# A change to a kernel

A Trainium2 kernel in raw Bass. Each change is traced through the code before it is run; then its result is given, and at the end why.

## The inputs

From the reference program:

~~~python
kernel_name = 'mk_xattn_ffn_d4_seqx_r4_d3f5b5'
~~~

The reference program's inputs, by name, type and shape:

~~~text
x: float32 [16, 128, 256]
ctx_1024: float32 [16, 128, 256]
mask_BxSxS2_ff0: float32 [16, 128, 128]
L0_xattn_Wq: float32 [256, 1024]
L0_xattn_bq: float32 [1024]
L0_xattn_Wk: float32 [256, 1024]
L0_xattn_bk: float32 [1024]
L0_xattn_Wv: float32 [256, 1024]
L0_xattn_bv: float32 [1024]
L0_xattn_Wu: float32 [1024, 256]
L0_xattn_bu: float32 [256]
L0_ffn_enc_w: float32 [256, 512]
L0_ffn_enc_b: float32 [512]
L0_ffn_s2c_w: float32 [512, 64]
L0_ffn_s2c_b: float32 [64]
L0_ffn_r_w1: float32 [64, 64]
L0_ffn_r_b1: float32 [64]
L0_ffn_r_w2: float32 [64, 8]
L0_ffn_r_b2: float32 [8]
L0_ffn_e_w1: float32 [8, 64, 256]
L0_ffn_e_b1: float32 [8, 256]
L0_ffn_e_w2: float32 [8, 256, 64]
L0_ffn_e_b2: float32 [8, 64]
L0_ffn_c2s_w: float32 [64, 512]
L0_ffn_c2s_b: float32 [512]
L0_ffn_dec_w: float32 [512, 256]
L0_ffn_dec_b: float32 [256]
L0_ffn_ln_g: float32 [256]
L0_ffn_ln_b: float32 [256]
L1_xattn_Wi: float32 [256, 256]
L1_xattn_bi: float32 [256]
L1_xattn_Wg: float32 [256, 256]
L1_xattn_bg: float32 [256]
L1_xattn_A: float32 [256, 256]
L1_xattn_Bm: float32 [256, 256]
L1_xattn_Wo: float32 [256, 256]
L1_xattn_bo: float32 [256]
L1_xattn_decay: float32 [1, 16, 1]
L1_ffn_router_w: float32 [64, 256]
L1_ffn_w_gate: float32 [64, 256, 192]
L1_ffn_w_up: float32 [64, 256, 192]
L1_ffn_w_down: float32 [64, 192, 256]
L1_ffn_ws_gate_up: float32 [256, 384]
L1_ffn_ws_down: float32 [192, 256]
L2_xattn_w_igate: float32 [4, 768]
L2_xattn_b_igate: float32 [4]
L2_xattn_w_fgate: float32 [4, 768]
L2_xattn_b_fgate: float32 [4]
L2_xattn_ln_weight: float32 [256]
L2_ffn_w_gate: float32 [1024, 256]
L2_ffn_w_up: float32 [1024, 256]
L2_ffn_w_down: float32 [256, 1024]
L3_xattn_ln_g: float32 [256]
L3_xattn_ln_b: float32 [256]
L3_xattn_cln_g: float32 [256]
L3_xattn_cln_b: float32 [256]
L3_xattn_Wq: float32 [256, 1024]
L3_xattn_Wkv: float32 [256, 128]
L3_xattn_Wout: float32 [1024, 256]
L3_xattn_W1: float32 [256, 2048]
L3_xattn_W2: float32 [1024, 256]
L3_ffn_U1: float32 [256, 64]
L3_ffn_V1: float32 [64, 1024]
L3_ffn_b1: float32 [1024]
L3_ffn_U2: float32 [1024, 64]
L3_ffn_V2: float32 [64, 256]
L3_ffn_b2: float32 [256]
~~~

## The kernel

This version passes the check below. Parts that the changes do not touch are left out, as marked.

~~~python
from contextlib import ExitStack
import concourse.bass as bass
from concourse import mybir
ALU = mybir.AluOpType
ACT = mybir.ActivationFunctionType
AX = mybir.AxisListType
F32 = mybir.dt.float32
BF16 = mybir.dt.bfloat16
I32 = mybir.dt.int32
U32 = mybir.dt.uint32
P = 128
B, S, D = 16, 128, 256
KD = D // P
BC = 2
TOK = BC * S
NCH = B // BC
H, HD = 16, 64
HM = H * HD // P
FAN = 4
# ... lines 20 to 22 left out
TOPK = 8
HL, DL = 4, 64
INNER = 1024
EPS = 1e-5
LEAD = 512
LAYOUT = {
    "attn": [("wk", KD * 1024), ("wv", KD * 1024), ("bk", HM), ("bq", HM), ("bv", HM), ("wq", KD * 1024),
             ("wu", HM * D), ("bu", D)],
# ... lines 31 to 34 left out
    "rec": [("wi", KD * D), ("bi", KD), ("wg", KD * D), ("bg", KD), ("a", KD * D), ("bm", KD * D),
# ... lines 36 to 39 left out
    "mqa": [("wq", KD * 1024), ("wk", KD * P), ("wv", KD * P), ("wout", HM * D), ("w1", KD * 2 * INNER),
            ("w2", INNER // P * D), ("ln_g", KD), ("ln_b", KD), ("cln_g", KD), ("cln_b", KD)],
    "low": [("u1", KD * P), ("v1", INNER // 2), ("b1", INNER // P), ("u2", INNER // P * 64), ("v2", D), ("b2", D)],
}
CONSTS = [("tri", P), ("tokens", B), ("slot_base", NE), ("spare", B * TOPK), ("late", P)]
COLS = {stage: sum(n for _, n in parts) for stage, parts in LAYOUT.items()}
class Steps:
    def __init__(self, sem):
        self.sem, self.end, self.table, self.next = sem, LEAD, {}, 0
    def plan(self, stage, names, iterations):
        self.table[stage] = (self.end, {n: k for k, n in enumerate(names)}, len(names))
        assert len(set(names)) == len(names)
        self.end += len(names) * iterations
        self.table[stage, "end"] = self.end
    def at(self, stage, i, name, back=0):
        start, index, n = self.table[stage]
        return i * n + (start + index[name] + 1 - back * n)
    def one(self, stage, name):
        index = self.table[stage][1]
        assert index[name] == self.next % len(index), (stage, name, self.next % len(index))
        self.next = (self.next + 1) % len(index)
        return 1
    def all(self, stage):
        return self.table[stage, "end"]
SPACE = 24832
RUN = ['attn', 'spike', 'rec', 'moe', 'mlstm', 'bit', 'mqa', 'low']
# ... lines 66 to 69 left out
def block_program(nc, ins, out, ctx):
# ... lines 71 to 93 left out
    w_place = {0: sb("w_even", [P, max(COLS[s] for s in ("attn", "rec", "mqa"))]),
               1: sb("w_odd", [P, max(COLS[s] for s in ("spike", "moe", "bit"))])}
    WPLACE = {"attn": (0, 0), "spike": (1, 0), "rec": (0, 0), "moe": (0, COLS["rec"]), "mlstm": (0, COLS["rec"] + COLS["moe"]),
              "bit": (1, 0), "mqa": (0, 0), "low": (1, 0)}
    space = sb("space", [P, SPACE])
    shape_consts = sb("shape_consts", [P, sum(n for _, n in CONSTS)])
    def C(name):
        at = sum(n for k, (m, n) in enumerate(CONSTS) if k < [m for m, _ in CONSTS].index(name))
        return shape_consts[:, at:at + dict(CONSTS)[name]]
    bank = [ctx.enter_context(nc.psum_tensor(f"bank{n}", [P, 512], F32)) for n in range(8)]
# ... lines 104 to 142 left out
    def stage(name, iterations, pe, act, dve, pool):
        for s, names in ((pe_s, pe), (act_s, act), (dve_s, dve), (pool_s, pool)):
            s.plan(name, names, iterations)
# ... lines 146 to 151 left out
    def after(st, i, lane=""):
        return tuple(lambda name, back=0, s=s: (s.sem, s.at(st, i, f"{name}{lane}", back)) for s in (pe_s, act_s, dve_s, pool_s))
    def signals(steps, st, lane=""):
        return lambda name: (steps.sem, steps.one(st, f"{name}{lane}"))
    def both(names):
        parts = [n if isinstance(n, tuple) else (n,) for n in names]
        return [f"{name}{lane}" for part in parts for lane in "AB" for name in part]
    def in_turns(body):
        lanes = [body(0), body(1)]
        while lanes:
            lanes = [b for b in lanes if next(b, "end") != "end"]
# ... lines 163 to 166 left out
    LN_DVE = ["bn0", "bn1", "ag0", "ag1", "veps", "nmr"]
    def place(i, lane, chunk=None):
        if lane is None:
            return (i if chunk is None else chunk), 0, ""
        return 2 * i + lane, lane, "AB"[lane]
    def stats(st, i, lane=None, chunk=None, ahead=None):
        c, n, end = (i + ahead, 1, "X") if ahead is not None else place(i, lane, chunk)
        PE, ACTS, DVE, POOL = after(st, i, end)
        done = signals(dve_s, st, end)
        if ahead is None:
            nc.vector.wait_ge(*DVE("res1" if st == "bit" else "res"))
            nc.vector.sem_inc(held, 1)
        for b in range(BC):
            nc.vector.bn_stats(bnst[n][:, b, :], x[:, bass.ds(c * BC + b, 1), :]).then_inc(*done(f"bn{b}"))
            yield
        for b in range(BC):
            nc.vector.wait_ge(*DVE(f"bn{b}"))
            nc.vector.sem_inc(held, 1)
            nc.vector.bn_aggr(mv[n][:, b, :], bnst[n][:, b, :]).then_inc(*done(f"ag{b}"))
            yield
        nc.vector.wait_ge(*DVE("ag1"))
        nc.vector.tensor_scalar(veps[n][:], mv[n][:, :, 1], EPS, None, ALU.add).then_inc(*done("veps"))
        yield
        nc.vector.wait_ge(*POOL("rstd"))
        nc.vector.scalar_tensor_tensor(nmr[:, bass.ds(c * BC, BC)], mv[n][:, :, 0], -1.0, rstd[:, bass.ds(c * BC, BC)],
                                       ALU.mult, ALU.mult).then_inc(*done("nmr"))
        yield
    def stats_root(st, i, lane=None, chunk=None, ahead=None):
        c, n, end = (i + ahead, 1, "X") if ahead is not None else place(i, lane, chunk)
        PE, ACTS, DVE, POOL = after(st, i, end)
# ... lines 197 to 200 left out
    def prep(st, i, lane=None, chunk=None):
        c, n, end = place(i, lane, chunk)
        done = signals(act_s, st, end)
# ... lines 204 to 207 left out
    def turn_x(st, i, lane=None, dst=None):
        c, n, end = place(i, lane)
        PE, ACTS, DVE, POOL = after(st, i, end)
        dst = bank[7] if dst is None else dst
        nc.tensor.wait_ge(*ACTS("prep1"))
# ... lines 213 to 215 left out
        last.then_inc(*signals(pe_s, st, end)("xT"))
        yield
    def copy_xT(st, i, lane=None, src=None):
        c, n, end = place(i, lane)
        src = bank[7] if src is None else src
        nc.vector.wait_ge(pe_s.sem, pe_s.at(st, i, f"xT{end}"))
        nc.vector.tensor_copy(xnT[n][:].rearrange("p k t -> p (k t)"), src[:]).then_inc(*signals(dve_s, st, end)("xT"))
        yield
    def alone(steps):
        for _ in steps:
            pass
# ... lines 227 to 236 left out
    UNITS = 2 * HM // FAN * BC
    AW = weights["attn"]
    wk, wv, wq = (AW(n).rearrange("p (k m) -> p k m", k=KD) for n in ("wk", "wv", "wq"))
    wu = AW("wu").rearrange("p (k n) -> p k n", k=HM)
    qT, kT, mT = (area(n, [P, HM, TOK], at) for n, at in (("qT", 0), ("kT", 2048), ("mT", 4096)))
    v = area("v", [P, BC, H * HD], 6144)
    prob = area("prob", [P, 4, FAN, P], 8192)
    probT = area("probT", [P, 2, FAN, P], 10240)
# ... lines 245 to 259 stand in the diff
        return [a if t is None else f"{a}{t}" for slot_steps in order for a, t in slot_steps]
    LN_X = [f"{n}X" for n in LN_DVE]
# ... lines 262 to 269 stand in the diff
        def load_ctx(c):
            sp.dma_start(ctxT[0][:], ctxT_dram[:, :, bass.ds(c * TOK, TOK)]).then_inc(ctxT_loaded, 16)
        KV = 2 * KD * 1024 + 3 * HM
        sp.dma_start(w_place[0][:, 0:KV], ins["w_attn"][:, 0:KV]).then_inc(w_loaded["attn"], 16)
        load_ctx(0)
        sp.dma_start(x[:, 0:B, :], x_dram).then_inc(x_loaded, 16)
        sp.dma_start(w_place[0][:, KV:COLS["attn"]], ins["w_attn"][:, KV:]).then_inc(attn_rest_loaded, 16)
        with sp.Fori(0, NCH - 1) as i:
            sp.wait_ge(pe_s.sem, pe_s.at("attn", i, "v11"))
# ... lines 279 to 281 left out
    def attn_pe():
        pe, st = nc.tensor, "attn"
# ... lines 284 to 286 left out
        with pe.Fori(0, NCH) as i:
            PE, ACTS, DVE, POOL = after(st, i)
            done = signals(pe_s, st)
            def project(g):
# ... lines 291 to 296 left out
                else:
                    w, src = (wk, ctxT[0]) if g[0] == "k" else (wq, xnT[0])
                    for m in range(2):
                        mm = 2 * int(g[1]) + m
                        for k in range(KD):
                            last = nc.tensor.matmul(dst[:, m * TOK:(m + 1) * TOK], w[:, k, mm * P:(mm + 1) * P], src[:, k, :],
                                                    start=k == 0, stop=k == KD - 1)
                last.then_inc(*done(g))
            def project_out(b, ks, name):
                for k in ks:
                    last = nc.tensor.matmul(bank[6][:, b * D:(b + 1) * D], mT[:, k, b * P:(b + 1) * P], wu[:, k, :],
                                            start=k == 0, stop=k == HM - 1)
                last.then_inc(*done(name))
            pe.wait_ge(ctxT_loaded, i * 16 + 16)
            for g in ("k0", "k1", "v00", "v01"):
                project(g)
            pe.wait_ge(attn_rest_loaded, 16)
            pe.wait_ge(*ACTS("v11", back=1))
            alone(turn_x(st, i))
            pe.wait_ge(*DVE("xT"))
            project("q0")
            project("q1")
            for slot_steps in PORDER:
                for what, t in slot_steps:
# ... lines 321 to 326 stand in the diff
                        if what == "out0a":
                            project_out(0, range(HM // 2), what)
                        elif what == "out0":
                            project_out(0, range(HM // 2, HM), what)
                        else:
                            project(what)
                        continue
                    b, u, par = unit(t)
                    rows = slice(HD * par, HD * par + HD)
                    if what == "S":
                        if t == 0:
                            pe.wait_ge(*DVE("q1"))
                        if t == 2:
                            pe.wait_ge(*DVE("q3"))
                        if t >= 2:
                            pe.wait_ge(*ACTS(f"exp{t - 2}"))
# ... lines 343 to 346 left out
                    elif what == "T":
                        pe.wait_ge(*POOL(f"norm{t}"))
                        if t >= 2:
                            pe.wait_ge(*DVE(f"copy{t - 2}"))
                        for j in range(FAN):
                            last = nc.tensor.transpose(bank[2 + t % 2][:, j * P:(j + 1) * P], prob[:, t % 4, j, :], ident[:])
                    else:
                        pe.wait_ge(*DVE(f"copy{t}"))
# ... lines 355 to 362 left out
                    last.then_inc(*done(f"{what}{t}"))
            pe.wait_ge(*DVE("o7"))
            project_out(1, range(HM), "out1")
    def attn_act():
        act, st = nc.scalar, "attn"
        act.sem_inc(act_s.sem, LEAD)
        act.wait_ge(dve_s.sem, dve_s.all("attn_first"))
        with act.Fori(0, NCH) as i:
            PE, ACTS, DVE, POOL = after(st, i)
            done = signals(act_s, st)
            def values(g):
                act.wait_ge(*PE(g))
                b, half = int(g[1]), int(g[2])
                nc.scalar.copy(v[:, b, half * 512:(half + 1) * 512], bank[GROUP_BANK[g]][:]).then_inc(*done(g))
            act.wait_ge(*DVE("nmrX", back=1))
            act.sem_inc(held, 1)
            alone(prep(st, i))
# ... lines 380 to 385 stand in the diff
                for j in range(FAN):
# ... lines 387 to 394 stand in the diff
        alone(stats_root("attn_first", 0, ahead=0))
        with pool.Fori(0, NCH) as i:
            PE, ACTS, DVE, POOL = after(st, i)
            done = signals(pool_s, st)
            pool.wait_ge(*ACTS("prep1"))
            pool.sem_inc(held, 1)
            nc.gpsimd.tensor_tensor(x[:, bass.ds(i * BC, BC), :], x[:, bass.ds(i * BC, BC), :],
                                    AW("bu").unsqueeze(1).to_broadcast([P, BC, D]), ALU.add).then_inc(*done("bu"))
            for t in range(UNITS):
                if t == XSLOT - 1:
                    alone(stats_root(st, i, ahead=1))
                pool.wait_ge(*DVE(f"rec{t}"))
                nc.gpsimd.tensor_tensor(prob[:, t % 4], prob[:, t % 4], sm[:, 2, t % 4, :].unsqueeze(2).to_broadcast([P, FAN, P]),
                                        ALU.mult).then_inc(*done(f"norm{t}"))
            alone(stats_root(st, i))
    def attn_dve():
        dve, st = nc.vector, "attn"
# ... lines 412 to 417 left out
        alone(stats("attn_first", 0, ahead=0))
        with dve.Fori(0, NCH) as i:
# ... lines 420 to 430 left out
                                               HD ** -0.5, bq8[:, 2 * n:2 * n + 2].unsqueeze(2).to_broadcast([P, 2, TOK]),
                                               ALU.mult, ALU.add).then_inc(*done(g))
            keys("k0")
            keys("k1")
            alone(copy_xT(st, i))
            queries("q0")
# ... lines 437 to 443 stand in the diff
                        continue
                    b, u, par = unit(t)
                    if what == "max":
                        dve.wait_ge(*PE(f"S{t}"))
                        ins = nc.vector.tensor_reduce(sm[:, 0, t % 4, :], bank[t % 2][:].rearrange("p (j s) -> p j s", j=FAN),
                                                      AX.X, ALU.max, negate=True)
                    elif what == "rec":
                        dve.wait_ge(*ACTS(f"exp{t}"))
                        ins = nc.vector.reciprocal(sm[:, 2, t % 4, :], sm[:, 1, t % 4, :])
                    elif what == "copy":
                        dve.wait_ge(*PE(f"T{t}"))
                        ins = nc.vector.tensor_copy(probT[:, t % 2].rearrange("p j s -> p (j s)"), bank[2 + t % 2][:])
                    else:
                        dve.wait_ge(*PE(f"PV{t}"))
# ... lines 458 to 460 left out
                    ins.then_inc(*done(f"{what}{t}"))
            dve.wait_ge(*PE("out1"))
            dve.wait_ge(*POOL("bu"))
            nc.vector.tensor_tensor(x[:, bass.ds(i * BC, BC), :], bank[6][:].rearrange("p (b d) -> p b d", b=BC),
                                    x[:, bass.ds(i * BC, BC), :], ALU.add).then_inc(*done("res"))
            alone(stats(st, i))
# ... lines 467 to 496 left out
    stage("spike", NCH // 2,
          pe=both(["xT", "e0", "e1", "s2c", "rh", "lg"] + [(f"h{n}0", f"h{n}1") for n in range(EP)]
          + ["eo0", "eo1", "mT", "c0", "c1", "dec"]),
          act=both(["prep0", "prep1", "e0", "e1", "rh", "w"] + [f"h{n}" for n in range(EP)] + ["c0", "c1", "dec"]),
          dve=both(["xT", "s2c", "lg", "mx0", "mx1", "ix0", "ix1", "ixf", "gap", "h0"]
          + ["p00", "p01", "p10", "p11", "comb"] + ["h1", "h2", "h3"]
          + ["a0", "m0", "r0", "a1", "m1", "r1", "mT", "dadd", "dbn0", "dbn1", "dag0", "dag1", "dveps", "dn0", "dn1", "res"] + LN_DVE),
# ... lines 504 to 506 left out
    def spike_pe():
        pe, st = nc.tensor, "spike"
        others_done(pe, "attn")
        pe.wait_ge(w_loaded[st], 16)
        with pe.Fori(0, NCH // 2) as i:
            def chunk(lane):
# ... lines 513 to 516 left out
                pe.wait_ge(*DVE("xT"))
# ... lines 518 to 582 left out
        act, st = nc.scalar, "spike"
# ... lines 584 to 624 left out
        pool, st = nc.gpsimd, "spike"
# ... lines 626 to 645 left out
    def spike_dve():
        dve, st = nc.vector, "spike"
# ... lines 648 to 650 left out
        with dve.Fori(0, NCH // 2) as i:
            def chunk(lane):
# ... lines 653 to 664 left out
                dve.wait_ge(*PE("xT"))
                nc.vector.tensor_copy(xnT[lane][:].rearrange("p k t -> p (k t)"), bk[0][:]).then_inc(*done("xT"))
# ... lines 667 to 738 left out
                nc.vector.tensor_tensor(x[:, bass.ds(c * BC, BC), :], decn[lane][:], x[:, bass.ds(c * BC, BC), :], ALU.add).then_inc(*done("res"))
                yield
                yield from stats(st, i, lane)
            in_turns(chunk)
    RW = weights["rec"]
    wi, wg1, wa, wbm, wo1 = (RW(n).rearrange("p (k m) -> p k m", k=KD) for n in ("wi", "wg", "a", "bm", "wo"))
    gate = area("gate", [P, KD, S, B], 0)
    drive = area("drive", [P, KD, S, B], 4096)
    state = area("state", [P, KD, S, B], 8192)
# ... lines 748 to 760 left out
    stage("rec_in", NCH // 2, pe=both(["xT", "inp", "gate", "drive"]),
          act=both(["prep0", "prep1", "inp", "gate", "drive"]),
          dve=both(["c2"] + [f"r{c}" for c in CH] + ["xT", "ret", "gc", "cin"]), pool=[])
    stage("rec_0", 1, pe=["t0"], act=["t0"], dve=["z0"], pool=[])
    stage("rec_loop", (S - 2) // 2, pe=["t0", "t1"], act=["t0", "t1"], dve=["z0", "z1"], pool=[])
    stage("rec_9", 1, pe=["t0"], act=["t0"], dve=["z0"], pool=[])
    stage("rec", NCH, pe=["out"], act=["sT"], dve=["res"] + LN_DVE, pool=["bo", "rstd"])
# ... lines 768 to 773 left out
        st = "rec_in"
# ... lines 775 to 782 left out
    def rec_pe():
        pe, st = nc.tensor, "rec_in"
        others_done(pe, "spike")
        pe.wait_ge(w_loaded["rec"], 16)
        with pe.Fori(0, NCH // 2) as i:
            def chunk(lane):
# ... lines 789 to 792 left out
                for n, (w, src, what) in enumerate(((wi, ret[lane], "inp"), (wg1, inp[lane], "gate"))):
# ... lines 794 to 798 left out
                    last.then_inc(*done(what))
# ... lines 800 to 826 left out
        done = signals(pe_s, "rec_loop")
# ... lines 828 to 837 left out
        done = signals(pe_s, "rec")
        with pe.Fori(0, NCH) as i:
            PE, ACTS, DVE, POOL = after("rec", i)
            pe.wait_ge(*ACTS("sT"))
            pe.wait_ge(*DVE("res", back=1))
# ... lines 843 to 847 left out
    def rec_act():
        act, st = nc.scalar, "rec_in"
        others_done(act, "spike")
        act.wait_ge(w_loaded["rec"], 16)
# ... lines 852 to 884 left out
        done = signals(act_s, "rec_loop")
# ... lines 886 to 892 left out
        done = signals(act_s, "rec")
# ... lines 894 to 902 left out
    def rec_dve():
        dve, st = nc.vector, "rec_in"
        others_done(dve, "spike")
        dve.wait_ge(w_loaded["rec"], 16)
        with dve.Fori(0, NCH // 2) as i:
            def chunk(lane):
# ... lines 909 to 921 left out
                dve.wait_ge(*PE("xT"))
                nc.vector.tensor_copy(xnT[lane][:].rearrange("p k t -> p (k t)"), bk[0][:]).then_inc(*done("xT"))
                yield
                dve.wait_ge(*DVE("xT"))
# ... lines 926 to 939 left out
        done = signals(dve_s, "rec_loop")
# ... lines 941 to 948 left out
        done = signals(dve_s, "rec")
        with dve.Fori(0, NCH) as i:
# ... lines 951 to 953 left out
            nc.vector.tensor_tensor(x[:, bass.ds(i * BC, BC), :], bank[3][:].rearrange("p (b d) -> p b d", b=BC),
                                    x[:, bass.ds(i * BC, BC), :], ALU.add).then_inc(*done("res"))
            alone(stats("rec", i))
    def rec_pool():
        pool = nc.gpsimd
        others_done(pool, "spike")
        pool.wait_ge(w_loaded["rec"], 16)
        pool.wait_ge(act_s.sem, act_s.all("rec_in"))
        done = signals(pool_s, "rec")
# ... lines 963 to 974 left out
    MOE_LANE = 3014
# ... lines 976 to 991 left out
    slot = [area(f"slot{n}", [P, BC, TOPK], M0 + 1558 + n * MOE_LANE).bitcast(I32) for n in range(2)]
# ... lines 993 to 1015 left out
    added, acc_read = ([sem(f"{n}_{u}") for u in range(2)] for n in ("routed_rows_added", "routed_sum_read"))
# ... lines 1017 to 1034 left out
    def moe_sp():
# ... lines 1036 to 1038 left out
        sp.dma_start(xn_rows[B * S:B * S + P, :], zrow[:]).then_inc(rows_set, 16)
# ... lines 1040 to 1043 left out
        st = "moe_in"
        with sp.Fori(0, NCH // 2) as i:
            def chunk(lane):
                c = 2 * i + lane
                PE, ACTS, DVE, POOL = after(st, i, "AB"[lane])
                sp.wait_ge(*ACTS("prep1"))
# ... lines 1050 to 1067 left out
        with sp.Fori(0, NCH // 2) as i:
            for lane in range(2):
                sp.wait_ge(dve_s.sem, dve_s.at("moe", i, f"res{"AB"[lane]}", back=1))
# ... lines 1071 to 1073 left out
    def moe_pe():
        pe, st = nc.tensor, "moe_in"
# ... lines 1076 to 1078 left out
        with pe.Fori(0, NCH // 2) as i:
            def chunk(lane):
# ... lines 1081 to 1084 left out
                pe.wait_ge(*DVE("xT"))
# ... lines 1086 to 1099 left out
                for b in range(BC):
                    parts = [(tri_b, pickb[lane][:, b, :]), (ones_b, seen[:])] + [(ones_b, pickb[lane][:, 0, :])] * b
# ... lines 1102 to 1130 left out
        done = signals(pe_s, "moe_ex")
# ... lines 1132 to 1157 left out
        act, st = nc.scalar, "moe_in"
# ... lines 1159 to 1182 left out
        done = signals(act_s, "moe_ex")
# ... lines 1184 to 1260 left out
    def moe_dve():
        dve, st = nc.vector, "moe_in"
# ... lines 1263 to 1270 left out
        with dve.Fori(0, NCH // 2) as i:
            def chunk(lane):
# ... lines 1273 to 1276 left out
                dve.wait_ge(*PE("xT"))
                nc.vector.tensor_copy(xnT[lane][:].rearrange("p k t -> p (k t)"), bk[0][:]).then_inc(*done("xT"))
# ... lines 1279 to 1310 left out
                nc.vector.reciprocal(den1[lane][:, 1, :], den1[lane][:, 0, :]).then_inc(*done("rec"))
                yield
                dve.wait_ge(*DVE("rec"))
# ... lines 1314 to 1342 left out
                nc.vector.tensor_scalar(slot[lane][:], spill[lane][:], float(NSLOT), None, ALU.add).then_inc(*done("slot"))
# ... lines 1344 to 1371 left out
        done = signals(dve_s, "moe_ex")
# ... lines 1373 to 1383 left out
        with dve.Fori(0, NCH // 2) as i:
            def chunk(lane):
# ... lines 1386 to 1392 left out
                nc.vector.tensor_tensor(x[:, bass.ds(c * BC, BC), :], acc_in[lane][:, 1], x[:, bass.ds(c * BC, BC), :], ALU.add).then_inc(*done("res"))
# ... lines 1394 to 1400 left out
    MLSTM_LANE = 5600
# ... lines 1402 to 1414 left out
    cT = [area(f"cT{n}", [P, 2, BC * HL // 2, P], 4256 + n * MLSTM_LANE) for n in range(2)]
# ... lines 1416 to 1425 left out
        sp, st = nc.sync, "mlstm"
# ... lines 1427 to 1440 left out
    def mlstm_pe():
        pe, st = nc.tensor, "mlstm"
# ... lines 1443 to 1445 left out
        with pe.Fori(0, NCH // 2) as i:
            def chunk(lane):
# ... lines 1448 to 1453 left out
                pe.wait_ge(*DVE("xT"))
# ... lines 1455 to 1498 left out
        act, st = nc.scalar, "mlstm"
# ... lines 1500 to 1524 left out
        pool, st = nc.gpsimd, "mlstm"
# ... lines 1526 to 1541 left out
    def mlstm_dve():
        dve, st = nc.vector, "mlstm"
# ... lines 1544 to 1554 left out
        with dve.Fori(0, NCH // 2) as i:
            def chunk(lane):
# ... lines 1557 to 1560 left out
                dve.wait_ge(*PE("xT"))
                V.tensor_copy(xnT[lane][:].rearrange("p k t -> p (k t)"), bk[0][:]).then_inc(*done("xT"))
# ... lines 1563 to 1608 left out
                for par in range(2):
                    V.scalar_tensor_tensor(cT[lane][:, par].rearrange("p c s -> p (c s)"), bk[2 + par][:], DL ** -0.5,
                                           decayT[lane][:, par].rearrange("p c s -> p (c s)"), ALU.mult, ALU.mult).then_inc(*done(f"cT{par}"))
# ... lines 1612 to 1656 left out
                V.tensor_tensor(x[:, bass.ds(c * BC, BC), :], hce[lane][:], x[:, bass.ds(c * BC, BC), :], ALU.add).then_inc(*done("res"))
                yield
                yield from stats(st, i, lane)
# ... lines 1660 to 1662 left out
    KI = INNER // P
    NB_W = ("wg", "wu", "wd")
    QAT = EX0 + 3200
    wq_b = {n: area(f"q_{n}", [P, KD * INNER], QAT + k * 1024, BF16) for k, n in enumerate(NB_W)}
    wgq, wuq = (wq_b[n].rearrange("p (k f) -> p k f", k=KD) for n in ("wg", "wu"))
    wdq = wq_b["wd"].rearrange("p (k d) -> p k d", k=KI)
# ... lines 1669 to 1681 left out
    hqT = [area(f"hqT{n}", [P, BC, KI, P], 7168 + n * BIT_LANE, BF16) for n in range(2)]
    am, qs, qi, am2, qs2, qi2, sc_g, sc_u, sc_d = (
        [area(f"b{k}_{n}", [P, BC], 8192 + 2 * k + n * BIT_LANE) for n in range(2)] for k in range(9))
    bit_sum, bit_ready = sem("weight_magnitudes_summed"), sem("weights_quantised")
    HU = [(b, hh) for b in range(BC) for hh in range(2)]
    stage("bit", NCH // 2, pe=both(["xqT", "n0", "n1", "n2", "n3", "hT0", "hT1", "out0", "out1"]),
          act=both(["prep0", "prep1", "n0", "n1", "n2", "n3"]),
          dve=both(["am", "amc", "rq", "qs", "qi", "scg", "scu", "r0", "r1", "q", "xqT", "n0", "n1", "am20", "amc20", "rq20", "qs20",
                    "n2", "n3", "am21", "amc21", "rq21", "qs21", "qi20", "r20", "q20", "scd0", "hT0", "qi21", "r21", "q21", "scd1",
                    "hT1", "res0", "res1"] + LN_DVE),
# ... lines 1692 to 1698 left out
    def bit_pe():
        pe, st = nc.tensor, "bit"
        others_done(pe, "mlstm")
        pe.wait_ge(bit_ready, 1)
        with pe.Fori(0, NCH // 2) as i:
            def chunk(lane):
# ... lines 1705 to 1714 left out
                for n, (b, hh) in enumerate(HU):
# ... lines 1716 to 1723 left out
                for b in range(BC):
                    pe.wait_ge(*DVE(f"q2{b}"))
                    for k in range(KI):
# ... lines 1727 to 1729 left out
                for b in range(BC):
                    pe.wait_ge(*DVE(f"hT{b}"))
                    for k in range(KI):
                        last = nc.tensor.matmul(bk[3][:, b * D:(b + 1) * D], hqT[lane][:, b, k, :], wdq[:, k, :], start=k == 0, stop=k == KI - 1)
# ... lines 1734 to 1736 left out
    def bit_act():
        act, st = nc.scalar, "bit"
        others_done(act, "mlstm")
        with act.Fori(0, NCH // 2) as i:
            def chunk(lane):
# ... lines 1742 to 1745 left out
                for n, (b, hh) in enumerate(HU):
# ... lines 1747 to 1754 left out
        pool, st = nc.gpsimd, "bit"
# ... lines 1756 to 1762 left out
    def quantise_dve():
        dve, V = nc.vector, nc.vector
        dve.wait_ge(w_loaded["bit"], 16)
        for n, name in enumerate(NB_W):
# ... lines 1767 to 1774 left out
        for n, name in enumerate(NB_W):
# ... lines 1776 to 1783 left out
    def bit_dve():
        dve, st = nc.vector, "bit"
        V = nc.vector
        others_done(dve, "mlstm")
        with dve.Fori(0, NCH // 2) as i:
            def chunk(lane):
# ... lines 1790 to 1793 left out
                dve.wait_ge(*ACTS("prep1"))
# ... lines 1795 to 1848 left out
                for b in range(BC):
# ... lines 1850 to 1855 left out
                    V.tensor_scalar(hqb[lane][:, b, :], hr[lane][:, b, :], ROUND, 127.0, ALU.subtract, ALU.min).then_inc(*done(f"q2{b}"))
# ... lines 1857 to 1863 left out
                dve.wait_ge(*PE("out1"))
                for b in range(BC):
                    V.scalar_tensor_tensor(x[:, bass.ds(c * BC + b, 1), :], bk[3][:, b * D:(b + 1) * D], sc_d[lane][:, b:b + 1],
                                           x[:, bass.ds(c * BC + b, 1), :], ALU.mult, ALU.add).then_inc(*done(f"res{b}"))
                    yield
                yield from stats(st, i, lane)
# ... lines 1870 to 1874 left out
    QW = weights["mqa"]
    q_w = QW("wq").rearrange("p (k m) -> p k m", k=KD)
    k_w, v_w = (QW(n).rearrange("p (k m) -> p k m", k=KD) for n in ("wk", "wv"))
    wout = QW("wout").rearrange("p (k n) -> p k n", k=HM)
    w1 = QW("w1").rearrange("p (k f) -> p k f", k=KD)
    w2 = QW("w2").rearrange("p (k n) -> p k n", k=KI)
    q4 = area("q4", [P, HM, TOK], 0)
    m4 = area("m4", [P, HM, TOK], 2048)
    ff = area("ff", [P, KI, TOK], 4096)
# ... lines 1884 to 1889 left out
    ctx4 = area("ctx4", [P, BC, D], 10880)
    cn4 = area("cn4", [P, BC, D], 11392)
    cnT = area("cnT", [P, KD, TOK], 11904)
    th = area("th", [P, 2, TOK], 12416)
    gated4 = area("gated4", [P, 2, TOK], 12996)
    sm4 = area("sm4", [P, 3, 4, FAN], 12928)
    cbn = area("cbn", [P, BC, 6], 12976)
# ... lines 1897 to 1908 stand in the diff
        for t, steps4 in enumerate(DORDER4):
            dve_slots += [f"{a}{n}" for a, n in steps4] + CTX_DVE * (t == 1 and bool(ahead)) + ["cn0", "cn1"] * (t == 4 and bool(ahead))
        act_slots = [f"{a}{t}" for t in range(UNITS) for a in ("exp", "th")]
        if ahead:
            act_slots[10:10] = ["prep0", "prep1"]
# ... lines 1914 to 1920 stand in the diff
        with eng.Fori(0, NCH - 1) as i:
            chunk("mqa", i, i, True)
        chunk("mqa_last", 0, NCH - 1, False)
    def chunk_before(steps, c, name):
        return steps.sem, steps.at("mqa", c, name, back=1)
    def mqa_sp():
        sp = nc.sync
# ... lines 1928 to 1937 left out
        with sp.Fori(0, NCH - 2) as i:
            sp.wait_ge(dve_s.sem, dve_s.at("mqa", i, "cn1"))
            load_ctx(i + 2)
            sp.wait_ge(dve_s.sem, dve_s.at("mqa", i, f"add{UNITS - 1}"))
            load_mask(i + 1)
        sp.wait_ge(dve_s.sem, dve_s.at("mqa", NCH - 2, f"add{UNITS - 1}"))
        load_mask(NCH - 1)
    def mqa_pe():
# ... lines 1946 to 1948 left out
        def turn_ctx(st, i):
# ... lines 1950 to 1954 left out
            last.then_inc(*signals(pe_s, st)("cT"))
        def chunk(st, i, c, more):
            PE, ACTS, DVE, POOL = after(st, i)
            done = signals(pe_s, st)
            pe.wait_ge(*chunk_before(dve_s, c, "cT"))
# ... lines 1960 to 1964 left out
                    last = nc.tensor.matmul(bank[5][:, b * HD:(b + 1) * HD], cnT[:, k, b * P:(b + 1) * P], v_w[:, k, 0:HD],
                                            start=k == 0, stop=k == KD - 1)
            last.then_inc(*done("v"))
            for g in range(4):
                for m in range(2):
                    mm = 2 * g + m
                    for k in range(KD):
# ... lines 1972 to 1983 stand in the diff
                            last = nc.tensor.matmul(bank[t % 2][:, j * P:(j + 1) * P], q4[rows, FAN * u + j, b * P:(b + 1) * P],
                                                    k4[rows, b * P:(b + 1) * P], start=True, stop=True)
                    elif what == "F":
                        if t == 1:
                            pe.wait_ge(*chunk_before(dve_s, c, "res"))
                        if t >= 2:
# ... lines 1990 to 1994 left out
                    elif what == "T":
                        pe.wait_ge(*POOL(f"norm{t}"))
                        if t >= 2:
                            pe.wait_ge(*DVE(f"copy{t - 2}"))
                        for j in range(FAN):
                            last = nc.tensor.transpose(bank[2 + t % 2][:, j * P:(j + 1) * P], prob4[:, t % 4, j, :], ident[:])
                    else:
                        pe.wait_ge(*DVE(f"copy{t}"))
                        if b == 1 and par == 0:
                            pe.wait_ge(*DVE(f"o{t - 3}"))
                        last = nc.tensor.matmul(bank[4 + u][rows, :], v4[:, b, :], probT4[:, t % 2].rearrange("p j s -> p (j s)"),
                                                start=True, stop=True)
                    last.then_inc(*done(f"{what}{t}"))
            if more:
                pe.wait_ge(*DVE(f"f{KI - 2}"))
# ... lines 2010 to 2023 stand in the diff
        mqa_chunks(pe, chunk)
    def mqa_act():
        act = nc.scalar
        others_done(act, "bit")
        def chunk(st, i, c, more):
            PE, ACTS, DVE, POOL = after(st, i)
            done = signals(act_s, st)
            for t in range(UNITS):
                if t == 5 and more:
                    alone(prep(st, i, chunk=c + 1))
                act.wait_ge(*DVE(f"max{t}"))
                if t >= 4:
                    act.wait_ge(*PE(f"T{t - 4}"))
# ... lines 2037 to 2039 left out
                last.then_inc(*done(f"exp{t}"))
                act.wait_ge(*PE(f"F{t}"))
                nc.scalar.activation(th[:, t % 2, :], bank[7 - t % 2][:, 0:TOK], ACT.Tanh, scale=0.5).then_inc(*done(f"th{t}"))
        alone(prep("mqa_first", 0))
        mqa_chunks(act, chunk)
    def mqa_pool():
# ... lines 2046 to 2050 left out
        def chunk(st, i, c, more):
            done = signals(pool_s, st)
            for t in range(UNITS):
                pool.wait_ge(dve_s.sem, dve_s.at(st, i, f"rec{t}"))
# ... lines 2055 to 2058 left out
            alone(stats_root(st, i, chunk=c))
        ctx_root("mqa_first", 0)
        mqa_chunks(pool, chunk)
    def mqa_dve():
# ... lines 2063 to 2084 left out
        def turned(st, i):
            for what, src, dst, gain, shift in (("xT", bank[7], xnT[0], "ln_g", "ln_b"), ("cT", bank[4], cnT, "cln_g", "cln_b")):
                dve.wait_ge(pe_s.sem, pe_s.at(st, i, what))
                for k in range(KD):
                    last = V.tensor_scalar(dst[:, k, :], src[:, k * TOK:(k + 1) * TOK], QW(gain)[:, k:k + 1], QW(shift)[:, k:k + 1],
                                           ALU.mult, ALU.add)
                last.then_inc(*signals(dve_s, st)(what))
        def chunk(st, i, c, more):
# ... lines 2093 to 2102 left out
            for n, slot in enumerate(DORDER4):
                for what, t in slot:
                    b, u, par = unit(t)
                    if what == "add":
                        dve.wait_ge(*PE(f"S{t}"))
                        if t == 0:
                            dve.wait_ge(mask_loaded, c * 16 + 16)
                        if t >= 2:
                            dve.wait_ge(*ACTS(f"exp{t - 2}"))
                        ins = V.tensor_tensor(masked[:, t % 2], bank[t % 2][:].rearrange("p (j s) -> p j s", j=FAN), over(mask4[:, b, :], FAN), ALU.add)
                    elif what == "max":
                        dve.wait_ge(*DVE(f"add{t}"))
                        ins = V.tensor_reduce(sm4[:, 0, t % 4, :], masked[:, t % 2], AX.X, ALU.max, negate=True)
                    elif what == "rec":
                        dve.wait_ge(*ACTS(f"exp{t}"))
                        ins = V.reciprocal(sm4[:, 2, t % 4, :], sm4[:, 1, t % 4, :])
                    elif what == "copy":
                        dve.wait_ge(*PE(f"T{t}"))
                        ins = V.tensor_copy(probT4[:, t % 2].rearrange("p j s -> p (j s)"), bank[2 + t % 2][:])
                    elif what == "o":
                        dve.wait_ge(*PE(f"PV{t}"))
                        ins = V.tensor_copy(m4[:, FAN * u:FAN * u + FAN, b * P:(b + 1) * P], bank[4 + u][:].rearrange("p (j s) -> p j s", j=FAN))
                    elif what == "g":
                        dve.wait_ge(*ACTS(f"th{t}"))
                        ins = V.scalar_tensor_tensor(gated4[:, t % 2, :], th[:, t % 2, :], 1.0, bank[7 - t % 2][:, 0:TOK], ALU.add, ALU.mult)
                    else:
                        dve.wait_ge(*DVE(f"g{t}"))
                        ins = V.scalar_tensor_tensor(ff[:, t, :], gated4[:, t % 2, :], 0.5, bank[7 - t % 2][:, TOK:2 * TOK], ALU.mult, ALU.mult)
                    ins.then_inc(*done(f"{what}{t}"))
# ... lines 2132 to 2137 left out
            dve.wait_ge(*PE("out1"))
            V.tensor_tensor(x[:, bass.ds(c * BC, BC), :], bank[6][:].rearrange("p (b d) -> p b d", b=BC),
                            x[:, bass.ds(c * BC, BC), :], ALU.add).then_inc(*done("res"))
            alone(stats(st, i, chunk=c))
# ... lines 2142 to 2145 left out
    FW = weights["low"]
    RK = 64
    u1 = FW("u1").rearrange("p (k r) -> p k r", k=KD)
    v1 = FW("v1").rearrange("p (j m) -> p j m", m=P)
    u2 = FW("u2").rearrange("p (k r) -> p k r", k=KI)
    LOW_LANE = 2560
    pT5 = [area(f"pT5_{n}", [P, TOK], n * LOW_LANE) for n in range(2)]
    h5 = [area(f"h5_{n}", [P, KI, TOK], 256 + n * LOW_LANE) for n in range(2)]
    q5 = [area(f"q5_{n}", [RK, TOK], 2304 + n * LOW_LANE) for n in range(2)]
    stage("low", NCH // 2, pe=both(["xT", "p"] + [(f"h{g}0", f"h{g}1") for g in range(2)] + ["q", "out"]),
          act=both(["prep0", "prep1"] + [f"h{g}{half}" for g in range(2) for half in range(2)]),
          dve=both(["xT", "p", "q", "res"]), pool=both(["b2"]))
    def low_sp():
        sp, st = nc.sync, "low"
        with sp.Fori(0, NCH // 2) as i:
            def chunk(lane):
                c = 2 * i + lane
                PE, ACTS, DVE, POOL = after(st, i, "AB"[lane])
                sp.wait_ge(*DVE("res"))
# ... lines 2165 to 2167 left out
    def low_pe():
        pe, st = nc.tensor, "low"
        others_done(pe, "mqa_last")
        pe.wait_ge(w_loaded[st], 16)
        with pe.Fori(0, NCH // 2) as i:
            def chunk(lane):
# ... lines 2174 to 2177 left out
                pe.wait_ge(*DVE("xT"))
# ... lines 2179 to 2183 left out
                for g in range(2):
                    for half in range(2):
                        rows = slice(RK * half, RK * half + RK)
                        for j in range(2):
                            last = nc.tensor.matmul(bk[2 + half - 2 * g][:, j * TOK:(j + 1) * TOK], v1[rows, 2 * g + j, :], pT5[lane][rows, :],
# ... lines 2189 to 2191 left out
                for m in range(KI):
                    pe.wait_ge(*ACTS(f"h{m // 4}{1}"))
                    last = nc.tensor.matmul(bk[2][0:RK, 0:TOK], u2[:, m, :], h5[lane][:, m, :], start=m == 0, stop=m == KI - 1)
# ... lines 2195 to 2203 left out
        act, st = nc.scalar, "low"
# ... lines 2205 to 2222 left out
    def low_pool():
# ... lines 2224 to 2226 left out
        st = "low"
        with pool.Fori(0, NCH // 2) as i:
            def chunk(lane):
# ... lines 2230 to 2232 left out
                pool.wait_ge(*ACTS("prep1"))
# ... lines 2234 to 2237 left out
    def low_dve():
        dve, st = nc.vector, "low"
        V = nc.vector
        others_done(dve, "mqa_last")
        with dve.Fori(0, NCH // 2) as i:
            def chunk(lane):
# ... lines 2244 to 2247 left out
                dve.wait_ge(*PE("xT"))
                V.tensor_copy(xnT[lane][:].rearrange("p k t -> p (k t)"), bk[0][:]).then_inc(*done("xT"))
# ... lines 2250 to 2258 left out
                V.tensor_tensor(x[:, bass.ds(c * BC, BC), :], bk[3][:].rearrange("p (b d) -> p b d", b=BC),
                                x[:, bass.ds(c * BC, BC), :], ALU.add).then_inc(*done("res"))
# ... lines 2261 to 2270 left out
    def _(sp):
# ... lines 2272 to 2280 left out
    def _(pe):
# ... lines 2282 to 2284 left out
    def _(act):
# ... lines 2286 to 2288 left out
    def _(dve):
# ... lines 2290 to 2292 left out
    def _(pool):
        for f in pool_prog:
            f()
def pack(inputs):
# ... lines 2297 to 2301 left out
    def col(v, n=P):
        return v.reshape(-1, n).T
# ... lines 2304 to 2307 left out
    def put(stage, parts):
        cols = []
        for name, n in LAYOUT[stage]:
            v = parts[name]
            assert v.shape[1] == n and v.shape[0] in (P, 64), (stage, name, v.shape, n)
# ... lines 2313 to 2322 left out
    w["spike"] = put("spike", dict(
# ... lines 2324 to 2326 left out
        ew1=e_w1, eb1=a(p + "e_b1").reshape(NE0 * 2, P).T,
# ... lines 2328 to 2331 left out
    w["rec"] = put("rec", dict(wi=rows(a(p + "Wi").T), bi=col(a(p + "bi")), wg=rows(a(p + "Wg").T), bg=col(a(p + "bg")),
                               a=rows(a(p + "A").T), bm=rows(a(p + "Bm").T), wo=rows(a(p + "Wo").T), bo=all_rows(a(p + "bo")),
# ... lines 2334 to 2337 left out
    w["moe"] = put("moe", dict(router=rows(a(p + "router_w").T), sgu=rows(a(p + "ws_gate_up")), sdown=rows(np.concatenate([down, pad], 0))))
# ... lines 2339 to 2343 left out
    gates = np.concatenate([a(p + "w_igate"), a(p + "w_fgate")], 0).T
# ... lines 2345 to 2347 left out
    w["bit"] = put("bit", dict(wg=rows(a(p + "w_gate").T), wu=rows(a(p + "w_up").T), wd=rows(a(p + "w_down").T)))
    p = "L3_xattn_"
    kv = a(p + "Wkv")
    w["mqa"] = put("mqa", dict(wq=rows(a(p + "Wq")), wk=rows(np.concatenate([kv[:, :HD]] * 2, 1)), wv=rows(np.concatenate([kv[:, HD:]] * 2, 1)),
                               wout=rows(a(p + "Wout")), w1=rows(a(p + "W1")), w2=rows(a(p + "W2")), ln_g=col(a(p + "ln_g")),
                               ln_b=col(a(p + "ln_b")), cln_g=col(a(p + "cln_g")), cln_b=col(a(p + "cln_b"))))
    p = "L3_ffn_"
    v1 = a(p + "V1").reshape(64, 4, 2, P).transpose(2, 0, 1, 3).reshape(P, -1)
# ... lines 2356 to 2384 left out
~~~

## The check

Each version is built for the chip and then run in the instruction-level simulator with its race detector on. The run must end, and the outputs must be finite and agree with the reference within bounds. A version can fail by a data race, a semaphore race, a deadlock, NaN or inf, wrong values, a read of memory that it has not written, or a refusal by the build. The simulator fills memory that was never written with NaN and refuses most reads of bytes that still belong to an earlier tile.

## Change 1, to the kernel above

~~~diff
--- before.py
+++ after.py
@@ -245,15 +245,16 @@
     sm = area("sm", [P, 3, 4, FAN], 11264)
     bq8 = area("bq8", [P, HM], 11328)
     GROUP_BANK = dict(k0=0, k1=1, v00=2, v01=3, q0=4, q1=5, k2=6, q2=7, k3=5, q3=4, v10=6, v11=7)
-    FILL = {0: ["k2", "q2"], 1: ["k3", "q3"], 2: ["v10"], 3: ["v11"], 8: ["out0a"], 9: ["out0"]}
+    FILL_FIRST = {0: ["k2"], 2: ["v10"]}
+    FILL = {0: ["q2"], 1: ["k3", "q3"], 5: ["v11"], 8: ["out0a"], 9: ["out0"]}
     SLOTS = range(UNITS + 3)
     def at_slot(t, *parts):
         return [(what, t - late) for what, late in parts if 0 <= t - late < UNITS]
-    PORDER = [at_slot(t, ("S", 0)) + [(g, None) for g in FILL.get(t, []) if t < 8] + at_slot(t, ("T", 2), ("PV", 3))
+    PORDER = [[(g, None) for g in FILL_FIRST.get(t, [])] + at_slot(t, ("S", 0)) + [(g, None) for g in FILL.get(t, []) if t < 8] + at_slot(t, ("T", 2), ("PV", 3))
               + [(g, None) for g in FILL.get(t, []) if t >= 8] for t in SLOTS]
     def unit(t):
         return t // 4, t % 4 // 2, t % 2
-    DORDER = [at_slot(t, ("max", 0)) + [(g, None) for g in FILL.get(t, []) if g[0] in "kq"] + at_slot(t, ("rec", 1), ("copy", 2))
+    DORDER = [[(g, None) for g in FILL_FIRST.get(t, []) if g[0] in "kq"] + at_slot(t, ("max", 0)) + [(g, None) for g in FILL.get(t, []) if g[0] in "kq"] + at_slot(t, ("rec", 1), ("copy", 2))
               + [("o", t - 3)] * (t >= 3 and t % 2 == 0) for t in SLOTS]
     XSLOT = 5
     def names_of(order):
@@ -262,8 +263,8 @@
     stage("attn_first", 1, pe=[], act=[], dve=LN_X, pool=["rstdX"])
     stage("attn", NCH,
           pe=["k0", "k1", "v00", "v01", "xT", "q0", "q1"] + names_of(PORDER) + ["out1"],
-          act=["prep0", "prep1", "v00", "v01", "exp0", "exp1", "exp2", "v10", "exp3", "v11"] + [f"exp{t}" for t in range(4, UNITS)],
-          dve=["k0", "k1", "xT", "q0", "q1"] + names_of(DORDER[:XSLOT]) + LN_X + names_of(DORDER[XSLOT:]) + ["res"] + LN_DVE,
+          act=["prep0", "prep1", "v00", "v01", "exp0", "exp1", "v10", "exp2", "exp3", "exp4", "exp5", "v11", "exp6", "exp7"],
+          dve=["k0", "k1", "xT", "q0", "q1"] + names_of(DORDER[:XSLOT]) + LN_X[:-1] + names_of(DORDER[XSLOT:XSLOT + 1]) + LN_X[-1:] + names_of(DORDER[XSLOT + 1:]) + ["res"] + LN_DVE,
           pool=["bu"] + [f"norm{t}" for t in range(XSLOT - 1)] + ["rstdX"] + [f"norm{t}" for t in range(XSLOT - 1, UNITS)] + ["rstd"])
     def attn_sp():
         sp = nc.sync
@@ -321,6 +322,8 @@
                     if t is None:
                         if what == "k2":
                             pe.wait_ge(*DVE("res", back=1))
+                        if what == "v10":
+                            pe.wait_ge(*DVE("k2"))
                         if what == "out0a":
                             pe.wait_ge(*ACTS("v10"))
                             pe.wait_ge(*DVE("o3"))
@@ -380,6 +383,10 @@
             values("v00")
             values("v01")
             for t in range(UNITS):
+                if t == 2:
+                    values("v10")
+                if t == 6:
+                    values("v11")
                 act.wait_ge(*DVE(f"max{t}"))
                 if t >= 4:
                     act.wait_ge(*PE(f"T{t - 4}"))
@@ -387,8 +394,6 @@
                     last = nc.scalar.activation(prob[:, t % 4, j, :], bank[t % 2][:, j * P:(j + 1) * P], ACT.Exp,
                                                 bias=sm[:, 0, t % 4, j:j + 1], accum_out=sm[:, 1, t % 4, j:j + 1])
                 last.then_inc(*done(f"exp{t}"))
-                if t in (2, 3):
-                    values(f"v1{t - 2}")
     def attn_pool():
         pool, st = nc.gpsimd, "attn"
         pool.wait_ge(attn_rest_loaded, 16)
@@ -437,7 +442,11 @@
             queries("q1")
             for n, slot_steps in enumerate(DORDER):
                 if n == XSLOT:
-                    alone(stats(st, i, ahead=1))
+                    next_stats = stats(st, i, ahead=1)
+                    for _ in LN_X[:-1]:
+                        next(next_stats)
+                if n == XSLOT + 1:
+                    alone(next_stats)
                 for what, t in slot_steps:
                     if t is None:
                         (keys if what[0] == "k" else queries)(what)
@@ -1897,12 +1906,13 @@
     cmv = area("cmv", [P, BC, 2], 12988)
     cveps = area("cveps", [P, BC], 12992)
     crstd = area("crstd", [P, BC], 12994)
-    PORDER4 = [at_slot(t, ("S", 0), ("F", 0), ("T", 2), ("PV", 3)) for t in SLOTS]
+    PORDER4 = [at_slot(t, *((("F", 0), ("S", 0)) if t == 0 else (("S", 0), ("F", 0))), ("T", 2)) + [("out0a", None)] * (t == 8)
+               + at_slot(t, ("PV", 3)) + [("out0", None)] * (t == 9) for t in SLOTS]
     DORDER4 = [at_slot(t, ("add", 0), ("max", 0), ("rec", 1), ("copy", 2)) + [("o", t - 3)] * (t >= 3 and t % 2 == 0)
                + at_slot(t, ("g", 1), ("f", 1)) for t in SLOTS]
     CTX_DVE = ["cbn0", "cbn1", "cag0", "cag1", "cveps"]
     def names4(order):
-        return [f"{a}{t}" for slot in order for a, t in slot]
+        return [a if t is None else f"{a}{t}" for slot in order for a, t in slot]
     for name, count, ahead in (("mqa_first", 1, None), ("mqa", NCH - 1, True), ("mqa_last", 1, False)):
         lead = name == "mqa_first"
         dve_slots = []
@@ -1914,7 +1924,7 @@
         if lead:
             stage(name, count, pe=["xT", "cT"], act=["prep0", "prep1"], dve=CTX_DVE + ["cn0", "cn1", "xT", "cT"], pool=["crstd"])
         else:
-            stage(name, count, pe=["k", "v", "q0", "q1", "q2", "q3"] + names4(PORDER4) + ["xT", "cT"] * ahead + ["out0", "out1"],
+            stage(name, count, pe=["k", "v", "q0", "q1", "q2", "q3"] + names4(PORDER4) + ["xT", "cT"] * ahead + ["out1"],
                   act=act_slots, dve=["k", "v", "q0", "q1", "q2", "q3"] + dve_slots + ["xT", "cT"] * ahead + ["res"] + LN_DVE,
                   pool=["norm0"] + ["crstd"] * ahead + [f"norm{t}" for t in range(1, UNITS)] + ["rstd"])
     def mqa_chunks(eng, chunk):
@@ -1972,12 +1982,27 @@
                         last = nc.tensor.matmul(bank[g][:, m * TOK:(m + 1) * TOK], q_w[:, k, mm * P:(mm + 1) * P], xnT[0][:, k, :],
                                                 start=k == 0, stop=k == KD - 1)
                 last.then_inc(*done(f"q{g}"))
-            pe.wait_ge(*DVE("q3"))
+            def project_out(b, parts, name):
+                for src, w in parts:
+                    for k in range(HM):
+                        last = nc.tensor.matmul(bank[6][:, b * D:(b + 1) * D], src[:, k, b * P:(b + 1) * P], w[:, k, :],
+                                                start=src is ff and k == 0, stop=src is m4 and k == HM - 1)
+                last.then_inc(*done(name))
             for slot in PORDER4:
                 for what, t in slot:
+                    if what == "out0a":
+                        pe.wait_ge(*DVE(f"f{KI - 1}"))
+                        project_out(0, [(ff, w2)], what)
+                        continue
+                    if what == "out0":
+                        pe.wait_ge(*DVE("o3"))
+                        project_out(0, [(m4, wout)], what)
+                        continue
                     b, u, par = unit(t)
                     rows = slice(HD * par, HD * par + HD)
                     if what == "S":
+                        if t == 0:
+                            pe.wait_ge(*DVE("q3"))
                         if t >= 2:
                             pe.wait_ge(*DVE(f"add{t - 2}"))
                         for j in range(FAN):
@@ -2010,14 +2035,8 @@
                 alone(turn_x(st, i))
                 pe.wait_ge(*DVE("o5"))
                 turn_ctx(st, i)
-            pe.wait_ge(*DVE(f"f{KI - 1}"))
-            for b in range(BC):
-                pe.wait_ge(*DVE(f"o{4 * b + 3}"))
-                for n, (src, w) in enumerate(((ff, w2), (m4, wout))):
-                    for k in range(HM):
-                        last = nc.tensor.matmul(bank[6][:, b * D:(b + 1) * D], src[:, k, b * P:(b + 1) * P], w[:, k, :],
-                                                start=n == 0 and k == 0, stop=n == 1 and k == HM - 1)
-                last.then_inc(*done(f"out{b}"))
+            pe.wait_ge(*DVE("o7"))
+            project_out(1, [(ff, w2), (m4, wout)], "out1")
         alone(turn_x("mqa_first", 0))
         turn_ctx("mqa_first", 0)
         pe.wait_ge(dve_s.sem, dve_s.all("mqa_first"))
~~~

### Trace

1. The hunks, in order.
   - Fill order: adds `FILL_FIRST` and changes `FILL`, so the PE order changes for k2, v10, v11 (banks 6 and 7) and the DVE order for k2.
   - Plan names: the attn `act` and `dve` lists are reordered.
   - PE attn: v10 gains a wait on DVE k2.
   - ACT attn: v10 is copied before exp2 and v11 before exp6; the old copies after exp2 and exp3 go.
   - DVE attn: the ahead statistics are split, five steps at slot 5 and nmrX before slot 6.
   - `PORDER4`, `names4` and the mqa PE plan: F0 goes before S0, `out0a` enters slot 8, `out0` enters slot 9.
   - PE mqa: `project_out` on bank 6, with the waits on f7, o3 and o7 moved in front of its calls; the q3 wait moves into S0; the old closing loop over b goes.

2. Attn PE order by hand. Slot 0: k2, S0, q2. Slot 1: S1, k3, q3. Slot 2: v10, S2, T0. Slot 5: S5, v11, T3, PV2. Slot 8: T6, PV5, out0a. Slot 9: T7, PV6, out0. Slot 10: PV7. Does v10 overwrite k2 in bank 6 before DVE reads it? The old order had S2's wait on q3 in front. The new `pe.wait_ge(*DVE("k2"))` replaces it. v11 shares bank 7 with q2 and comes after S2's `DVE("q3")`, and q2 precedes q3 on DVE. k2 itself takes bank 6 after `DVE("res", back=1)`. S0 needs k0, k1, q0 and q1 only, which `DVE("q1")` covers.

3. Attn DVE order. Slot 0: k2, max0, q2. Slot 1: max1, k3, q3, rec0. k2 waits for PE k2, which comes before S0 on PE, so there is no cycle. The next chunk's k2 writes kT only after PE k2, itself behind S7 of the chunk before on PE; the Trainium skill's TensorE page says matmuls complete in program order.

4. Attn ACT: the trip gives exp0, exp1, v10, exp2, exp3, exp4, exp5, v11, exp6, exp7, exactly the plan list. ACT's v10 waits for PE v10, which needs DVE k2 and no exp. ACT's v11 waits for PE v11, behind S5, which needs exp3. Both are reachable.

5. Does PV read v before it is copied? Lines 355 to 362 are left out, so any explicit wait is unseen. From the printed lines, `copy{t}` leads back through T, norm and rec to `exp{t}`. Half 0 of v holds heads 0 to 7, which is u = 0 in natural head order; PV4 and PV5 then need v10, and PV6 and PV7 need v11. ACT issues v10 before exp4 and v11 before exp6, so the chain reaches both copies. An explicit wait on v11 at PV4 would not close a cycle either, since PE v11 sits in slot 5 and PV4 in slot 7.

6. The split statistics. `stats` yields bn0, bn1, ag0, ag1, veps, nmr: six. `for _ in LN_X[:-1]` runs five, then slot 5 emits max5, rec4, copy3, then `alone(next_stats)` emits nmrX. The plan lists `LN_X[:-1]`, `DORDER[5:6]`, `LN_X[-1:]`: the same. Pool computes rstdX before norm4 and needs only veps; nmrX waits on rstdX. DVE copy3 needs norm3, which precedes rstdX on pool. No cycle.

7. Plan names in mqa. PE gets `names4(PORDER4)`, then xT and cT when ahead, then out1. The code signals out0a and out0 inside the slots and out1 at the end, so the assertion in `one` holds. `names4` handles a `None` index, and the PE loop uses `continue` before `unit(t)`.

8. F0 before S0: F0 writes `bank[7]`. Its last DVE reader is xT from the turn before; after the first chunk, the opening `chunk_before(dve_s, c, "cT")` is after xT on DVE, and chunk 0 stands behind the wait on `dve_s.all("mqa_first")`. S0 uses bank 0, whose q0 is read before q3; the wait moved to S0 keeps this. Slot 1's F1 keeps its wait on res for bank 6.

9. `out0a` in slot 8. The PE list for t = 8: S8 and F8 are outside 0..7, so `at_slot` gives T6; then `[("out0a", None)]`; then `at_slot(t, ("PV", 3))` gives PV5. So PE issues T6, out0a, PV5. out0a begins with `pe.wait_ge(*DVE(f"f{KI - 1}"))`, with KI = 1024 // 128 = 8, so f7.

10. Where is f7 on DVE? `DORDER4` for t = 8: add and max drop out, rec7 and copy6 remain, then `[("o", t - 3)] * (t >= 3 and t % 2 == 0)` gives o5, then g7 and f7. DVE order: rec7, copy6, o5, g7, f7. Does o5 need anything behind out0a? Its branch is `dve.wait_ge(*PE(f"PV{t}"))` with t = 5, so PV5.

11. The cycle: PE out0a waits for DVE f7; f7 stands behind o5 in DVE's program; o5 waits for PE PV5; PV5 stands behind out0a in PE's program. Could a count from elsewhere release either? `Steps.at` gives f7 the position after o5 and g7, and `dve_s` advances one per named step, so DVE cannot reach that value before o5 has run. PE's value for PV5 is one above out0a's and is reached only after out0a. The Trainium skill's overview page says each engine has its own instruction stream and they meet only through semaphores, so a wait at the head of each stream holds everything behind it. The attn order escapes because there PV5 precedes out0a.

12. The remaining places. out0 in slot 9 waits on o3, from DVE slot 6, which would be harmless. In `project_out`, `start=src is ff and k == 0` opens b's columns once, and out0 continues them with no start; nothing else in bank 6 intervenes after F7. out1 waits on o7 and follows out0 in bank 6. These would be sound if reached.

13. Weighing. The attn changes close on the printed lines, except that PV's own waits are unseen. The mqa cycle is in the first mqa chunk, needs no particular schedule and uses only printed lines. No data fault was found before it. The forecast is a deadlock in mqa chunk 0: PE held at out0a for f7 and DVE held at o5 for PV5.

Verdict before the run: it deadlocks (chance of passing: 2 in 100).

### Result

The version deadlocked.

~~~text
DeadlockException: Deadlock detected!
simulate(): machine quiescent with 46 timeline(s) still parked — deadlock:
  core 0 I-2069: parked on SemWait { wait: SyncWait { sync_type: semaphore, id: 102, ant_name: Some("vector_steps"), wait_mode: sem_ge_reg, wait_value: None, wait_reg: Some("PE_tmp_2066") }, receive_overhead_ns: 29 }
  core 0 I-3621: parked on SemWait { wait: SyncWait { sync_type: semaphore, id: 102, ant_name: Some("vector_steps"), wait_mode: sem_ge_reg, wait_value: None, wait_reg: Some("Activation_tmp_3618") }, receive_overhead_ns: 8 }
[cut]
~~~

## Trying a fix

Step 11 found this cycle. `I-2069`, waiting through `PE_tmp_2066` on `vector_steps`, fits `out0a` awaiting `f7`; `I-3621` is an Activation wait, likely downstream. The message is cut. `PORDER4` must put `PV5` first; attn already does.

~~~diff
--- before.py
+++ after.py
@@ -1907,6 +1907,6 @@
     cveps = area("cveps", [P, BC], 12992)
     crstd = area("crstd", [P, BC], 12994)
-    PORDER4 = [at_slot(t, *((("F", 0), ("S", 0)) if t == 0 else (("S", 0), ("F", 0))), ("T", 2)) + [("out0a", None)] * (t == 8)
-               + at_slot(t, ("PV", 3)) + [("out0", None)] * (t == 9) for t in SLOTS]
+    PORDER4 = [at_slot(t, *((("F", 0), ("S", 0)) if t == 0 else (("S", 0), ("F", 0))), ("T", 2), ("PV", 3))
+               + [("out0a", None)] * (t == 8) + [("out0", None)] * (t == 9) for t in SLOTS]
     DORDER4 = [at_slot(t, ("add", 0), ("max", 0), ("rec", 1), ("copy", 2)) + [("o", t - 3)] * (t >= 3 and t % 2 == 0)
                + at_slot(t, ("g", 1), ("f", 1)) for t in SLOTS]
~~~

PE now issues T6, PV5, out0a. PV5 releases o5, then g7 and f7 can run, and f7 releases out0a. The plan uses the same `PORDER4`, so names and counts still agree. Bank 6 is free after f7, and T7 and PV6 use banks 3 and 5 before out0. The remaining risk is an ordering in left-out lines, such as the waits of attn PV or mqa F0, that the deadlock hid. Chance of passing: 88 in 100.

The patched version passed the check.

The run confirms that the program ends and passes the check with `out0a` behind PV5; the patched version was not run on a chip. The patch cures the fault and gives up only the issue of `out0a` ahead of PV5. "must put `PV5` first" is too strong: in slot 8 of `DORDER4`, g7 and f7 placed before o5 would break the cycle too. The attn hunks and F0 before S0 were not tested alone.

## Why change 1 failed

The deciding rule comes from the code and from the Trainium skill's overview: each engine runs its own stream, and the streams meet only at semaphores, so a wait must not stand ahead of a step that its own release needs. Before the change, the wait on f7 stood behind all of `PORDER4`, so every PV was issued before it.

A chip would hang too, since both waits are unsatisfiable there (not run).

The trace in hindsight. The forecast was right and for the right cause. Steps 9 to 11 decided it. One side remark in step 11 is false: it says that the attn order escapes because PV5 precedes `out0a` there. In attn, `out0a` waits for v10 and o3, and o3 stands in DVE's slot 6, before o5, so it would escape even with `out0a` in front of PV5. Step 5 rested on left-out lines for the waits of attn's PV, and step 6 on left-out lines for what rstdX needs. The patched version keeps every attn change, so in the simulator those doubts close, as do step 8's F0 before S0 and step 12's split accumulation in bank 6. The trace named no second fault, and the run showed none.

To carry over. When a step that waits is moved earlier in one engine's program, list everything that stands before its awaited step on the other engine, in that slot or an earlier one, and check that none of it waits, directly or through a further engine, for something the first engine now issues after the moved step.
